# A change to a kernel

A Trainium2 kernel in raw Bass. Each change is traced through the code before it is run; then its result is given, and at the end why.

## The inputs

The reference program's inputs, by name, type and shape:

~~~text
L0_attn_Z_in: float32 [4, 256, 256]
L0_attn_A_l: float32 [32, 32]
L0_attn_r_l: float32 [1]
L0_attn_B_l: float32 [32, 32]
L0_attn_C_l: float32 [32, 32]
L0_ffn_rn_pre1: float32 [256]
L0_ffn_rn_pre2: float32 [256]
L0_ffn_rn_post1: float32 [256]
L0_ffn_rn_post2: float32 [256]
L0_ffn_rn_post: float32 [256]
L0_ffn_w_gate: float32 [256, 1024]
L0_ffn_w_up: float32 [256, 1024]
L0_ffn_w_down: float32 [1024, 256]
L0_ffn_router_w: float32 [256, 8]
L0_ffn_router_scale: float32 [256]
L0_ffn_per_expert_scale: float32 [8]
L0_ffn_we_gate: float32 [8, 256, 128]
L0_ffn_we_up: float32 [8, 256, 128]
L0_ffn_we_down: float32 [8, 128, 256]
L1_attn_w_dkv: float32 [128, 256]
L1_attn_w_q: float32 [256, 256]
L1_attn_w_uk: float32 [256, 128]
L1_attn_w_uv: float32 [256, 128]
L1_attn_w_o: float32 [256, 256]
L1_ffn_wg: float32 [256, 8]
L1_ffn_w1: float32 [8, 128, 256]
L1_ffn_w2: float32 [8, 256, 128]
~~~

## The kernel

This version passes the check below. Parts that the changes do not touch are left out, as marked.

~~~python
from collections import namedtuple
from contextlib import ExitStack
import concourse.bass as bass
from concourse import mybir
F32 = mybir.dt.float32
F32R = mybir.dt.float32r
U32 = mybir.dt.uint32
ALU = mybir.AluOpType
ACT = mybir.ActivationFunctionType
AX = mybir.AxisListType
P = 128
D = 256
TOKENS = 1024
TILES = TOKENS // P
BT = 4
BLK = BT * P
KC = D // P
E = 8
J0 = 8
U0 = J0 + E
U1 = E
LN_EPS = 1e-5
RMS_EPS = 1e-6
ROOT = float(D) ** -0.5
SA = 32
HEADS = 16
HD = D // HEADS
# ... lines 28 to 34 stand in the diff
TOP0 = 2
Z_RING = 3
BASE_OUT = 6
STAGES = ["ffn0", "attn0", "ffn0", "ffn1", "attn1", "ffn1"]
NORMS = [(0, 0), (0, 1), (1, 0), (2, 0), (1, 1), (2, 1), (3, 0), (3, 1), (4, 0), (4, 1), (5, 0), (5, 1)]
HOSTED = (1, 2)
BY_ACT = 7
WA = 2 * D + 2 * P + D + D + 2 * D
W_Q, W_C, W_K, W_V, W_O = 0, 2 * D, 3 * D, 4 * D, 5 * D
PAIRS = HEADS // 2
PAIR = 2 * HD
K_ROWS = 3 * PAIR
ONE_COL = K_ROWS + 4
GROUP = 4
TURN = 7
SUM = 14
OUT_STEPS = (28, 30, 33, 35, 37, 39)
V_STEPS = (25, 41)
LN_STEPS = (57, 61)
Z_STEP = 66
HALF = PAIRS // 2
SLOTS = 16
STACKED = 16 * 9
HALVES = SLOTS // HALF
Stage = namedtuple("Stage", "s kind p gap k before after d0 d1")
FAR = 3.0e38
NA = 3
N_SETUP = 6
def program(nc, x_in, w0, w1, wr, pre, posts, att0, r0, ident_in, cap_in, iota_in, wa, rows_in, bias_in, split_out, z_rows, y_rows,
            out,
            stages=STAGES):
    with ExitStack() as ctx:
# ... lines 67 to 70 left out
        ps = ctx.enter_context(nc.psum_tensor("ps", [P, 8, 512], F32))
# ... lines 72 to 92 left out
        ah = sb("ah", [P, NA, BLK], F32R)
        al = sb("al", [P, NA, BLK], F32R)
# ... lines 95 to 162 left out
        kh, kl = ah, al
# ... lines 164 to 172 left out
        oth, otl = [[t[:, i, :].rearrange("p (t c q) -> p t c q", t=2, c=KC) for t, i in ((a, 2), (a, 2), (a, 2), (q, 0))]
                    for a, q in ((ah, qh), (al, ql))]
# ... lines 175 to 251 left out
        zph_s = sem("slot_z_hi")
# ... lines 253 to 312 left out
        f0, norms = blocks["ffn0"], len(NORMS)
# ... lines 314 to 318 left out
        def zt_count(p):
            return sum(1 for st in plan for b in range(2) if norm(st, b) <= p)
        def norm(st, b):
            return st.p + b * st.gap
        def last_norm(p):
            return max(i for i in range(p) if NORMS[i][1] == NORMS[p][1])
        def x_count(fb):
            return [st.s for st in plan if st.kind == "ffn0" and st.k == fb // 2 * 2][0] + 1
        def hosted(fb):
            return fb - 1 if fb in HOSTED else None
        def pair(n):
            fb, v = divmod(n, U0)
            return fb > 0 and DENSE <= v < LAST
        def dense_unit(v):
            return v if v < DENSE else v - PAIRS0
        def pair_no(n):
            fb, v = divmod(n, U0)
            return PAIRS0 * (fb - 1) + v - DENSE
        def pair_tiles(n):
            return [t for t in (2 * (n % U0 - DENSE), 2 * (n % U0 - DENSE) + 1) if t < SLOT_TILES]
        def y_uses(n):
            return pair_no(n) // 2 + 1
        z_ring = stage[:, :, :].rearrange("p s d -> p (s d)").rearrange("p (r d) -> p r d", r=Z_RING)
        def z_pair(n):
            h, l = [w[:, BASE_OUT + n % 2, :].rearrange("p (c q) -> p c q", c=KC) for w in (w1_h, w1_l)]
            return h, l
        def z_slot(n):
            m = len(pair_tiles(n))
# ... lines 347 to 355 stand in the diff
            return dram[P * t[0]:P * (t[-1] + 1), :].rearrange("(t p) d -> p t d", p=P)
        FIN, HOST = 6, 9
        def units(st, b, kind):
            return {"ffn0": U0, "ffn1": U1}[kind] * ({"ffn0": st.d0, "ffn1": st.d1}[kind] + b * (st.kind == kind))
        def before(st, b):
            return st.kind if b else st.before
        attn1_p = [st.p for st in plan if st.kind == "attn1"][0]
        blocks_before_attn1 = [st.d1 for st in plan if st.kind == "attn1"][0] if "attn1" in stages else 0
        def prepare_at(st, b):
            return 5 if b == 0 and st.before != "ffn0" else 4
        last_ffn0 = max(st.s for st in plan if st.kind == "ffn0")
        WL = 4
        TK = 11
        PV_BANK = 5
        MISC_BANK, OUT_BANK = 6, 7
        def q_bank(b, m):
            return (3, 7 if b else 0)[m]
        def c_bank(b):
            return 2
        def k_bank(b, m):
            return ((1, MISC_BANK), (4, PV_BANK))[b][m]
        def v_bank(n):
            return OUT_BANK if n >= 2 else 2 + n
        def head(hd):
            return hd // 2 % SLOTS, hd % 2
        def pair_scores(gp):
            bank = ps[:, gp % 2, :]
# ... lines 383 to 388 left out
        def _(sp):
            def load_x(b):
                parts = 1 if b else 2
                for i in range(parts):
                    lo, hi = BT * b + BT * i // parts, BT * b + BT * (i + 1) // parts
                    sp.dma_start(x[:, lo:hi, :], x_in[P * lo:P * hi, :].rearrange("(t p) d -> p t d", p=P))\
                      .then_inc(x_in_s[2 * i + b], 16)
            def store(lo, hi):
                sp.dma_start(out[P * lo:P * hi, :].rearrange("(t p) d -> p t d", p=P), x[:, lo:hi, :]).then_inc(out_s, 16)
            def write(b, m, kind):
                hi, lo, hi_s, lo_s = ((qh, ql, qh_s, ql_s), (kh, kl, kh_s, kl_s))[kind]
                sp.wait_ge(hi_s, 2 * b + m + 1)
                sp.wait_ge(lo_s, 2 * b + m + 1)
                for i, src in enumerate((hi, lo)):
                    sp.dma_start(split_out[kind, i, b, P * m:P * (m + 1), :], src[:, m, :].bitcast(F32))\
                      .then_inc(written_s[kind][m], 16)
            def read(h):
# ... lines 406 to 416 left out
                for part, hl in enumerate((0, 0, 1)):
                    src = split_out[1, hl, b, rows, cols].rearrange("(a e r) q -> e r a q", e=2, r=HD)
                    for e in range(2):
                        r = PAIR * part + HD * e
                        sp.dma_start(ks[r:r + HD, slots, e, :].bitcast(F32), src[e]).then_inc(stack_s[i], 16)
            def load_weights(u):
                if u >= NST:
                    sp.wait_ge(w_lo, u - NST + 1)
                src, n = (w0[u], 3 * D) if u < U0 else (w1[u - U0], 2 * D)
                sp.dma_start(stage[:, u % NST, 0:n], src).then_inc(stage_s[u % NST], 16)
            def load_rows(n):
                q = pair_no(n)
                if n % U0 >= DENSE + Z_RING:
                    sp.wait_ge(ztp_ps, q - Z_RING + 1)
                sp.dma_start(z_slot(n), slot_rows(z_rows, n)).then_inc(zrow_s[q % Z_RING], 16)
            def store_rows(n):
                sp.wait_ge(y_s, pair_no(n) + 1)
                sp.dma_start(slot_rows(y_rows, n), y_slot(n)).then_inc(yrow_s[n % 2], 16)
            load_x(0)
            for u in range(U0):
                load_weights(u)
                if u == NST - 1:
                    load_x(1)
            sp.wait_ge(setup_rt, 1)
            sp.dma_start(z_rows.rearrange("(t p) d -> p t d", p=P),
                         tmp[:, 0:1, :].broadcast_to([P, SLOT_TILES, D])).then_inc(zero_in_s, 16)
            for fb in range(1, f0):
                later = [later_weights(fb, v) for v in range(DENSE)]
                later = [U0 + c for c in later if c is not None]
                if later:
                    sp.wait_ge(ztp_ps, PAIRS0 * (fb - 1))
                for u in later:
                    load_weights(u)
                sp.wait_ge(w_lo, later[-1] + 1 if later else U0)
                sp.wait_ge(scat_s, 16 * BT * TOP0 * fb)
                for i in range(Z_RING):
                    load_rows(U0 * fb + DENSE + i)
                for v in range(DENSE, LAST + 2):
                    if v + Z_RING < LAST:
                        load_rows(U0 * fb + v + Z_RING)
                    if v >= DENSE + 2:
# ... lines 458 to 465 stand in the diff
                sp.dma_start(wa_raw, wa).then_inc(wa_s, 16)
                sp.dma_start(bias[:, :], bias_in).then_inc(sel_in_s, 16)
                sp.dma_start(rows_raw, rows_in).then_inc(sel_in_s, 16)
                sp.wait_ge(pad_zero_s, 1)
                for part in range(3):
                    for e in range(2):
                        r = PAIR * part + HD * (1 - e)
                        sp.dma_start(ks[r:r + HD, :, e, :].bitcast(F32),
                                     pad[0:HD, 0:SEQ].bitcast(F32).rearrange("p (o q) -> p o q", o=1)
                                     .broadcast_to([HD, SLOTS, SEQ])).then_inc(zero_s, 16)
                sp.wait_ge(rows_s, 1)
                sp.dma_start(ks[K_ROWS:P, :, :, :].rearrange("p s e q -> p s (e q)").bitcast(F32),
                             pad[K_ROWS:P, :].bitcast(F32).rearrange("p (o q) -> p o q", o=1)
                             .broadcast_to([P - K_ROWS, SLOTS, 2 * SEQ])).then_inc(pad_s, 16)
                sp.wait_ge(zero_s, 6 * 16)
                for m, kind in ((0, 0), (1, 0), (0, 1), (1, 1)):
                    write(0, m, kind)
                for h in range(4):
                    read(h)
                for m, kind in ((0, 0), (0, 1), (1, 0), (1, 1)):
                    write(1, m, kind)
                for h in range(4, 8):
                    read(h)
            sp.wait_ge(x_s[0], len(stages))
            store(0, BT)
            sp.wait_ge(x_half_s, 1)
            store(BT, BT + 2)
# ... lines 493 to 496 left out
        def _(pool):
# ... lines 498 to 506 left out
            def ln_scale(p):
# ... lines 508 to 517 left out
                nc.gpsimd.tensor_scalar(zs_e[:, :], mv[:, :, 1], mul, add, ALU.mult, ALU.add).then_inc(zse_s, 1)
# ... lines 519 to 521 left out
                if p >= BY_ACT:
                    nc.gpsimd.tensor_scalar(mean_n[:, :], mv[:, :, 0], -1.0, None, ALU.mult).then_inc(mean_n_s, 1)
                nc.gpsimd.tensor_tensor(zs[:, :], zs_e[:, :], half[:, :], ALU.pow).then_inc(zs_s, 1)
                if p >= BY_ACT:
                    pool.wait_ge(mean_n_s, p - BY_ACT + 1)
                    pool.wait_ge(zs_s, p + 1)
                    nc.gpsimd.tensor_tensor(shift_z[:, :], mean_n[:, :], zs[:, :], ALU.mult).then_inc(shift_z_s, 1)
            def rms(i, squares, ready, fb, mul, add):
                pool.wait_ge(squares, fb + 1)
                nc.gpsimd.tensor_scalar(ssq_e[:, i, :], ssq[:, i, :], mul, add, ALU.mult, ALU.add).then_inc(rms_e_s, 1)
# ... lines 532 to 538 left out
            def hidden_lo(st, b):
                for c in range(U1):
                    n = U1 * (st.k + b) + c
                    slot = (U0 * f0 + n) % NA
# ... lines 543 to 547 left out
                    if n >= NA:
                        pool.wait_ge(down1_s, n - NA + 1)
                    nc.gpsimd.tensor_tensor(al[:, slot, :], act32[:, n % 2, :], ah[:, slot, :].bitcast(F32),
                                            ALU.subtract).then_inc(al1_s, 1)
                    if before(st, b) == "ffn0" and c == 2:
                        moe_rms(f0 - 1)
                        pool.wait_ge(comb_s, f0)
                    if before(st, b) == "ffn0" and c == 3:
                        sum_rms(f0 - 1)
# ... lines 557 to 601 left out
            for st in plan:
                for b in range(2):
                    if st.kind == "ffn1":
                        if before(st, b) == "ffn0":
                            gather_all(f0 - 1)
# ... lines 607 to 640 left out
        def _(pe):
            def split3(o, lh, ll, rh, rl, start, stop, **kw):
                pe.matmul(o, lh, rh, start=start, stop=False, **kw)
                pe.matmul(o, ll, rh, start=False, stop=False, **kw)
                return pe.matmul(o, lh, rl, start=False, stop=stop, **kw)
# ... lines 646 to 659 left out
            def logits_t(which, bank, first):
                if first:
                    pe.wait_ge(wr_split, 1)
                for kc in range(KC):
                    mm = split3(ps[:, bank, :], wr_h[:, which, kc, :], wr_l[:, which, kc, :],
# ... lines 665 to 671 left out
            def left_downs(st, b):
                if before(st, b) == "ffn0":
                    for i in (LAG, 1):
                        down0(units(st, b, "ffn0") - i)
                if before(st, b) == "ffn1":
                    for i in (LAG, 1):
# ... lines 678 to 689 left out
            def ups(n, g):
# ... lines 691 to 694 left out
                for kc in range(KC):
                    mm = split3(ps[:, 2 * (n % 2) + g, :], w0u_h[:, c, kc, g, :], w0u_l[:, c, kc, g, :],
# ... lines 697 to 702 left out
            def dense_block(st, b):
                for c in range(U0):
# ... lines 705 to 718 left out
                    if c >= LAG:
                        down0(c - LAG)
            def routed_block(st, b):
                fb = st.k + b
                a, host = hosted(fb), HOST
                for v in range(U0):
# ... lines 725 to 731 left out
                    if v == DENSE:
                        down0(n - LAG)
                        turn_rows(n + 1)
                        up_rows(n)
                    elif v == DENSE + 1:
                        down0(n - LAG)
                        turn_rows(n + 1)
                        turn_act(n - 1)
                        up_rows(n)
                    elif DENSE < v < LAST:
                        if v + 1 < LAST:
                            turn_rows(n + 1)
                        turn_act(n - 1)
                        up_rows(n)
                        down0(n - LAG)
                    elif v == LAST:
                        turn_act(n - 1)
                        ups(n, 0)
                        down0(n - LAG)
                        ups(n, 1)
                        down0(n - 1)
                    else:
                        ups(n, 0)
                        if v == 0:
                            pe.wait_ge(acc_s, E - 1)
                            if fb > 1:
                                pe.wait_ge(x_s[hosted(fb - 1)], 2)
                            logits(6, routed["ffn0", fb])
                        if v == 1:
                            ranks(fb)
                        if v == LAST + 1:
                            pe.wait_ge(y_s, PAIRS0 * fb)
                        ups(n, 1)
                        if LAG <= v < DENSE:
                            down0(n - LAG)
                    if v == 3:
                        load_table(fb)
                    if v == DENSE - 1:
                        turn_rows(n + 1)
                    if a is not None and v == host:
                        attn0_mt(a, 0)
                        attn0_px(a)
                    if a is not None and v == host + 1:
                        attn0_mt(a, 1)
                        attn0_scores(a, 0)
                    if a is not None and v == host + 2:
                        attn0_scores(a, 1)
                        attn0_out(a, 0)
            def ranks(fb):
                pe.wait_ge(sel_s, fb)
                if fb == 1:
                    pe.wait_ge(setup_rt, 6)
                pe.matmul(ps[:, 7, 0:BT * E], tri[:, :], sel_b[:, :, :].rearrange("p t e -> p (t e)"), start=True, stop=False,
                          skip_group_check=True)
                for t in range(BT):
                    one = sel_b[:, t:t + 1, :]
                    if t + 1 < BT:
                        pe.matmul(ps[:, 7, (t + 1) * E:BT * E].rearrange("p (t e) -> p t e", e=E), ones[:, :],
                                  one.broadcast_to([P, BT - 1 - t, E]), start=False, stop=False, skip_group_check=True)
                    mm = pe.matmul(ps[:, 7, BT * E:(BT + 1) * E], ones[:, :], sel_b[:, t, :], start=False,
                                   stop=t + 1 == BT, skip_group_check=True)
                mm.then_inc(rank_ps, 1)
            held = {}
            def load_table(fb):
                pe.wait_ge(table_s, fb)
                held[fb] = nc.values_load_multi_w_load_instructions(
                    tile_e[0:1, 0:SLOT_TILES], engines=[mybir.EngineType.PE], min_val=0, max_val=E - 1,
                    skip_runtime_bounds_check_because="the table is clamped to the experts on the chip")[1]
            def turn_rows(n):
                q = pair_no(n)
                pe.wait_ge(zrow_s[q % Z_RING], 16 * (q // Z_RING + 1))
                if n % U0 == DENSE:
                    pe.wait_ge(prod_s, n - 1)
                else:
# ... lines 806 to 812 stand in the diff
                q, (hi, lo) = pair_no(n), z_pair(n)
                pe.wait_ge(zph_s, q + 1)
                pe.wait_ge(zpl_s, q + 1)
                pe.wait_ge(prod_s, n - 1 if n % U0 == DENSE else n)
# ... lines 817 to 823 stand in the diff
                pe.wait_ge(prod_s, n + 1)
                if n % U0 >= DENSE + 2:
# ... lines 826 to 832 stand in the diff
                q = pair_no(n)
                if n % U0 > DENSE:
# ... lines 835 to 841 stand in the diff
                fb, v = divmod(n, U0)
                pe.wait_ge(ah_s, n + 1)
                pe.wait_ge(al_s, n + 1)
                if pair(n):
                    down_rows(n)
                    return
                c = dense_unit(v) if fb else v
                if c == 0 and fb:
                    pe.wait_ge(acc_s, E)
                    pe.wait_ge(dn_s, fb)
                if c == J0 and "attn0" in stages:
                    pe.wait_ge(a0_set, 3)
                if c == J0:
                    pe.wait_ge(tk, TK * routed["ffn0", fb] + 1)
                if c == J0 + 1:
                    pe.wait_ge(dn_s, fb + 1)
                if c >= J0 + 2:
                    pe.wait_ge(acc_s, c - J0 - 1)
                base = 4 if c < J0 or (c - J0) % 2 else 6
                for t in range(BT):
                    o = ps[:, base + t // 2, (t % 2) * D:(t % 2 + 1) * D]
                    start = (c == 0 and t % 2 == 0) if c < J0 else True
                    mm = split3(o, ah[:, n % NA, t * P:(t + 1) * P], al[:, n % NA, t * P:(t + 1) * P],
                                w0d_h[:, c, :], w0d_l[:, c, :], start, c >= J0 - 1, skip_group_check=c < J0)
                mm.then_inc(down_s, 1)
            def ffn1(st):
                k = st.k
                for b in range(2):
                    for c in range(U1):
                        n, fb = U1 * (k + b) + c, k + b
                        last_out = before(st, b) == "attn1"
                        if c == 0:
# ... lines 874 to 878 left out
                            if before(st, b) == "ffn0":
                                pe.wait_ge(prod_s, U0 * f0)
                            if fb:
                                pe.wait_ge(tk, TK * routed["ffn1", fb - 1] + 1)
                            logits_t(1, 3, not f0)
# ... lines 884 to 894 left out
                        for kc in range(KC):
                            mm = split3(ps[:, n % 3, :], w1_h[:, c, kc * P:(kc + 1) * P], w1_l[:, c, kc * P:(kc + 1) * P],
# ... lines 897 to 900 left out
                        if c >= LAG:
                            down1(n - LAG)
            def down1(n):
                c, slot = n % U1, (U0 * f0 + n) % NA
                pe.wait_ge(al1_s, n + 1)
                if f0 or n >= 2:
                    pe.wait_ge(acc_s, E + n - 1)
                if n == 1:
                    pe.wait_ge(dn_s, f0)
                if "attn1" in stages and n == U1 * 2:
                    pe.wait_ge(yt_s, 8)
                for t in range(BT):
                    mm = split3(ps[:, 6 - 2 * (n % 2) + t // 2, (t % 2) * D:(t % 2 + 1) * D],
                                ah[:, slot, t * P:(t + 1) * P], al[:, slot, t * P:(t + 1) * P],
# ... lines 915 to 962 left out
            def project_q(b, m):
                if b and m == 0:
                    pe.wait_ge(v_s, 2)
                for kc in range(KC):
                    w = W_Q + kc * D + m * P
                    mm = split3(ps[:, q_bank(b, m), :], wa_h[:, w:w + P], wa_l[:, w:w + P], zh[:, kc, :], zl[:, kc, :],
                                kc == 0, kc == KC - 1)
                mm.then_inc(q_ps, 1)
            def project_c(b):
                if b:
                    pe.wait_ge(v_s, 1)
                for kc in range(KC):
                    w = W_C + kc * P
                    mm = split3(ps[:, c_bank(b), :], wa_h[:, w:w + P], wa_l[:, w:w + P], zh[:, kc, :], zl[:, kc, :],
                                kc == 0, kc == KC - 1)
                mm.then_inc(c_ps, 1)
            def project_k(b, m):
# ... lines 980 to 985 left out
                split3(ps[:, k_bank(b, m), :], wa_h[:, w:w + P], wa_l[:, w:w + P], ch[:, :], cl[:, :], True, True)\
                    .then_inc(k_ps, 1)
            def project_v(n):
# ... lines 989 to 996 left out
                for i in range(2):
                    t = 2 * (n % 2) + i
                    mm = split3(ps[:, v_bank(n), i * D:(i + 1) * D], ch[:, t * P:(t + 1) * P],
# ... lines 1000 to 1083 left out
            def out_project(n, t):
                pe.wait_ge(oth_s, 2 * n + t + 1)
                pe.wait_ge(otl_s, 2 * n + t + 1)
                for kc in range(KC):
                    w = W_O + kc * D
                    mm = split3(ps[:, out_bank(n, t), 0:D], oth[n][:, t, kc, :], otl[n][:, t, kc, :],
# ... lines 1090 to 1127 left out
            last = st._replace(before=st.kind, d0=f0, d1=blocks["ffn1"])
            left_downs(last, 0)
        @block.scalar
        def _(act):
            def weights_hi(u):
                act.wait_ge(stage_s[u % NST], 16 * (u // NST + 1))
                raw = stage[:, u % NST, :]
                if u < U0:
                    if u == 0:
                        act.wait_ge(pre_s, 16)
                    for kc in range(KC):
                        nc.scalar.activation(w0u_h[:, u, kc, :, :], raw[:, kc * D:(kc + 1) * D], ACT.Copy,
                                             scale=pre_c[:, int(u >= J0), kc:kc + 1])
                    nc.scalar.activation(w0d_h[:, u, :], raw[:, 2 * D:3 * D], ACT.Copy).then_inc(w_hi, 1)
                else:
                    nc.scalar.activation(w1_h[:, u - U0, :], raw[:, 0:2 * D], ACT.Copy).then_inc(w_hi, 1)
            def normalise(p):
                b = NORMS[p][1]
                act.wait_ge(shift_z_s, p - BY_ACT + 1)
                act.wait_ge(zt_s, KC * zt_count(last_norm(p)))
                for t in range(BT):
                    a = nc.scalar.activation(z2[:, b, t, :], x[:, BT * b + t, :], ACT.Identity, bias=shift_z[:, t:t + 1],
                                             scale=zs[:, t:t + 1])
                a.then_inc(z_s, 1)
            def z_hi(p):
                for kc in range(KC):
                    act.wait_ge(zt_s, KC * (zt_count(p) - 1) + kc + 1)
                    nc.scalar.activation(zh[:, kc, :], ps[:, kc, :], ACT.Copy).then_inc(zh_s, 1)
            def squares(i, src, wait, before, done):
                act.wait_ge(*wait)
                if before[1]:
                    act.wait_ge(*before)
                for t in range(BT):
                    a = nc.scalar.activation(sq[:, t, :], src(t), ACT.Square, accum_out=ssq[:, i, t:t + 1])
                a.then_inc(done, 1)
            def logits_t_out(n, bank):
                act.wait_ge(lgt_ps_s, n + 1)
                nc.scalar.activation(lgt, ps[0:E, bank, :], ACT.Copy).then_inc(lgt_s, 1)
            def exps(n):
                act.wait_ge(lsh_s, n + 1)
                nc.scalar.activation(lex[:, :, :], lsh[:, :, :], ACT.Exp).then_inc(lex_s, 1)
            def gelu(n):
                act.wait_ge(gu_s, n + 1)
                if n >= 2:
                    act.wait_ge(prod_s, n - 1)
# ... lines 1173 to 1179 stand in the diff
            def act_hi(n):
# ... lines 1181 to 1187 stand in the diff
                if n >= NA:
                    act.wait_ge(down_s, n - NA + 1)
                nc.scalar.activation(dst, src, ACT.Copy).then_inc(ah_s, 1)
            def rows_hi(n):
# ... lines 1192 to 1198 stand in the diff
                    act.wait_ge(x_s[(n // U0 - 1) % 2], x_count(n // U0 - 1))
# ... lines 1200 to 1206 stand in the diff
                act.wait_ge(gate_s, fb)
                nc.scalar.activation(macc[:, t, :], macc[:, t, :], ACT.Copy, scale=gate_w[:, fb % 2, t, 0:1])\
                  .then_inc(scaled_s, 1)
            def dense_squares(fb):
                squares(0, lambda t: ps[:, 4 + t // 2, (t % 2) * D:(t % 2 + 1) * D],
                        (down_s, U0 * (fb + 1) if fb else J0), (csq_s, fb), dsq_s)
            def moe_squares(fb):
                squares(1, lambda t: macc[:, t, :], (mc_s, BT * fb) if fb else (acc_s, E), (dsq_s, fb + 1), msq_s)
            def sum_squares(fb):
                squares(2, lambda t: comb[:, t, :], (comb_s, fb + 1), (msq_s, fb + 1), csq_s)
            def left_hi(st, b):
                if before(st, b) == "ffn0":
                    act_hi(units(st, b, "ffn0") - 1)
            def ffn0(st):
                for b in range(2):
                    (routed_block if st.k + b else dense_block)(st, b)
            def dense_block(st, b):
                for c in range(U0):
                    if c == 0:
                        z_hi(norm(st, b))
                        weights_hi(1)
                    if c + 2 < U0:
                        weights_hi(c + 2)
                    if c:
                        act_hi(c - 1)
                    if c == 2:
                        logits_t_out(routed["ffn0", 0], 6)
# ... lines 1234 to 1236 left out
                    if c == J0 + 1:
                        dense_squares(0)
            def routed_block(st, b):
                fb = st.k + b
                a, host = hosted(fb), HOST
                for v in range(U0):
# ... lines 1243 to 1258 left out
                    if v == DENSE:
                        act_hi(n - 1)
                        rows_hi(n + 1)
                    elif v:
                        if pair(n + 1):
                            if v >= DENSE:
                                rows_hi(n + 1)
                        act_hi(n - 1)
                    if v == LAST:
                        y_out(n - 2)
                    gelu(n)
                    if v == DENSE - 1:
                        rows_hi(n + 1)
                    if DENSE + 2 <= v < LAST:
                        y_out(n - 2)
                    if v == LAST:
# ... lines 1275 to 1284 left out
            def ffn1(st):
                p, k = st.p, st.k
                for b in range(2):
                    for c in range(U1):
                        n, fb = U1 * (k + b) + c, k + b
                        if c == 0:
# ... lines 1291 to 1297 left out
                            if before(st, b) == "ffn0":
                                dense_squares(f0 - 1)
                        act.wait_ge(h1_s, n + 1)
                        if n >= NA:
                            act.wait_ge(down1_s, n - NA + 1)
                        if n >= 2:
                            act.wait_ge(al1_s, n - 1)
                        elif n == 0 and f0:
                            act.wait_ge(al_s, U0 * f0)
# ... lines 1307 to 1309 left out
                        nc.scalar.activation(ah[:, (U0 * f0 + n) % NA, :], ps[:, n % 3, :], ACT.Relu).then_inc(ah1_s, 1)
                        if c == (1 if before(st, b) == "ffn0" else 2):
                            exps(routed["ffn1", fb])
                        if before(st, b) == "ffn0" and c in (1, 2):
                            for t in range(2):
                                scale_first(f0 - 1, 2 * (c - 1) + t)
                        if before(st, b) == "ffn0" and c == 2:
                            moe_squares(f0 - 1)
                        if before(st, b) == "ffn0" and c == 3:
                            sum_squares(f0 - 1)
                        if c == prepare_at(st, b) + 1 and p + b + 1 < norms:
                            normalise(p + b + 1)
                        if fb == 1 and c == 2 and "attn1" in stages:
                            act.wait_ge(wa_s, 16)
                            nc.scalar.activation(wa_h[:, :], wa_raw, ACT.Copy).then_inc(wah_s, 1)
                        if fb == 1 and c == 4 and "attn1" in stages:
                            act.wait_ge(sel_in_s, 32)
                            nc.scalar.activation(pad[K_ROWS:P, :], rows_raw, ACT.Copy).then_inc(rows_s, 1)
            def q_hi(b, m):
# ... lines 1329 to 1331 left out
                nc.scalar.activation(qh[:, m, :], ps[:, q_bank(b, m), :], ACT.Copy, scale=-(HD ** -0.5)).then_inc(qh_s, 1)
            def c_hi(b):
                act.wait_ge(c_ps, b + 1)
                nc.scalar.activation(ch[:, :], ps[:, c_bank(b), :], ACT.Copy).then_inc(ch_s, 1)
            def k_hi(b, m):
# ... lines 1337 to 1339 left out
                nc.scalar.activation(kh[:, m, :], ps[:, k_bank(b, m), :], ACT.Copy).then_inc(kh_s, 1)
            def v_out(n):
# ... lines 1342 to 1346 left out
                nc.scalar.activation(va[:, t:t + 2, :, 0:HD], ps[:, v_bank(n), :].rearrange("p (t h d) -> p t h d", t=2, d=HD),
                                     ACT.Copy).then_inc(v_s, 1)
# ... lines 1349 to 1385 left out
            def shift_out(g):
# ... lines 1387 to 1390 left out
                nc.scalar.activation(qs[K_ROWS:P, slot:slot + 2, :],
                                     ps[K_ROWS:P, 2, :].rearrange("p (a q) -> p a q", a=2), ACT.Copy).then_inc(sht_s, 1)
# ... lines 1393 to 1398 left out
            def out_t(g):
# ... lines 1400 to 1402 left out
                nc.scalar.activation(ot[g // 4 % 2][:, g % 4, :], ps[:, PV_BANK, g % 2 * SEQ:(g % 2 + 1) * SEQ], ACT.Copy).then_inc(ot_s, 1)
            def out_hi(n, t):
                act.wait_ge(o2_ps, 2 * n + t + 1)
                nc.scalar.activation(oth[n][:, t, :, :].rearrange("p c q -> p (c q)"), ps[:, out_bank(n, t), 0:D], ACT.Copy)\
                  .then_inc(oth_s, 1)
            def attn0_mt(a, i):
                act.wait_ge(mt_ps_s, 2 * a + i + 1)
                nc.scalar.activation(mt[:, i, :, :], ps[:, 7, :], ACT.Copy).then_inc(mt_s, 1)
# ... lines 1411 to 1426 left out
        def _(dve):
# ... lines 1428 to 1430 left out
            def weights_lo(u):
                dve.wait_ge(w_hi, u + 1)
                raw = stage[:, u % NST, :]
                if u < U0:
                    for kc in range(KC):
                        V.scalar_tensor_tensor(w0u_l[:, u, kc, :, :].rearrange("p g m -> p (g m)"), raw[:, kc * D:(kc + 1) * D],
                                               pre_c[:, int(u >= J0), kc:kc + 1],
                                               w0u_h[:, u, kc, :, :].rearrange("p g m -> p (g m)").bitcast(F32),
                                               ALU.mult, ALU.subtract)
# ... lines 1440 to 1444 left out
            def router_weights():
# ... lines 1446 to 1448 left out
                for kc in range(KC):
                    V.tensor_scalar(wr_raw[:, 0, kc, :], wr_raw[:, 0, kc, :], pre_c[:, 2, kc:kc + 1], ROOT,
                                    ALU.mult, ALU.mult).then_inc(step, 1)
# ... lines 1452 to 1473 left out
            def normalise(p):
# ... lines 1475 to 1483 left out
                for t in range(BT):
                    i = V.tensor_scalar(z2[:, b, t, :], x[:, BT * b + t, :], mv[:, t, 0:1], zs[:, t:t + 1],
                                        ALU.subtract, ALU.mult)
# ... lines 1487 to 1519 left out
            def expert_weights(n, kind, slot):
                dve.wait_ge(lex_s, n + 1)
                tdone()
                tstep(V.tensor_tensor(em[:, :, :], lex[:, :, :], selm[:, :, :], ALU.mult))
# ... lines 1524 to 1528 left out
                tstep(V.tensor_tensor(gs[:, :, :], em[:, :, :], erec[:, :].rearrange("p (t o) -> p t o", o=1)
                                      .broadcast_to([P, BT, E]), ALU.mult))
                tdone()
                if kind == "ffn0":
                    pes = post_b[:, 3 * D:3 * D + E].rearrange("p (o e) -> p o e", o=1).broadcast_to([P, BT, E])
                    tstep(V.tensor_tensor(aff[:, slot, :, :], gs[:, :, :], pes, ALU.mult))
                else:
# ... lines 1536 to 1540 left out
                    tstep(V.scalar_tensor_tensor(aff[:, slot, :, :], gs1[:, :, :], 0.5, selm[:, :, :], ALU.mult, ALU.mult))
                assert steps["tk"] == TK * (n + 1)
            def accumulate(sums, ready, count, total, e, base, slot, n_tk):
                dve.wait_ge(ready, count)
                if e == 0:
                    dve.wait_ge(tk, n_tk)
                if total:
                    dve.wait_ge(acc_s, total)
                for t in range(BT):
                    o = ps[:, base + t // 2, (t % 2) * D:(t % 2 + 1) * D]
                    a = aff[:, slot, t, e:e + 1]
                    if e == 0:
                        i = V.tensor_scalar(sums[:, t, :], o, a, None, ALU.mult)
                    else:
                        i = V.scalar_tensor_tensor(sums[:, t, :], o, a, sums[:, t, :], ALU.mult, ALU.add)
                i.then_inc(acc_s, 1)
            def acc0(n):
                fb, c = divmod(n, U0)
                if c < J0 or fb:
                    return
                e = c - J0
                accumulate(macc, down_s, n + 1, e, e, 6 if e % 2 == 0 else 4, 0, TK * (routed["ffn0", 0] + 1))
            def product(n):
                dve.wait_ge(gelu_s, n + 1)
                if n >= 2:
                    dve.wait_ge(ah_s, n - 1)
                    dve.wait_ge(al_s, n - 1)
                if pair(n):
# ... lines 1569 to 1575 stand in the diff
                     .then_inc(prod_s, 1)
            def act_lo(n):
                dve.wait_ge(ah_s, n + 1)
                if n >= NA:
# ... lines 1580 to 1593 stand in the diff
                steps["rt"] = steps.get("rt", 0) + 1
            def rdone():
                dve.wait_ge(rt, steps["rt"])
            def chosen():
                return eq[:, :, :, 0:TOP0].rearrange("p t e r -> p t r e")
            def select(fb):
                tdone()
                if fb > 1:
                    dve.wait_ge(rank_ps, fb - 1)
                V.tensor_copy(sel_b[:, :, :], selm[:, :, :]).then_inc(sel_s, 1)
            def places(fb):
                dve.wait_ge(rank_ps, fb)
                if fb == 1:
                    dve.wait_ge(setup_rt, 6)
                count = ps[:, 7, BT * E:(BT + 1) * E].rearrange("p (e o) -> p e o", o=1)
                rstep(V.tensor_tensor(r_gt[:, :, :], count.broadcast_to([P, E, BT]),
                                      thresholds.rearrange("p (o k) -> p o k", o=1).broadcast_to([P, E, BT]), ALU.is_gt))
                rdone()
                rstep(V.tensor_reduce(r_nt[:, :], r_gt[:, :, :], AX.X, ALU.add))
                rdone()
                rstep(V.tensor_tensor(r_lt[:, :, :], lower[:, :, :],
                                      r_nt[:, :].rearrange("p (o e) -> p o e", o=1).broadcast_to([P, E, E]), ALU.mult))
                rdone()
                rstep(V.tensor_reduce(r_base[:, :], r_lt[:, :, :], AX.X, ALU.add))
                rdone()
                rstep(V.tensor_tensor(r_pos[:, :, :], ps[:, 7, 0:BT * E].rearrange("p (t e) -> p t e", e=E),
                                      r_base[:, :].rearrange("p (o e) -> p o e", o=1).broadcast_to([P, BT, E]), ALU.add))
                rdone()
                rstep(V.tensor_tensor(r_sel[:, :, :, :], chosen(),
                                      r_pos[:, :, :].rearrange("p t (o e) -> p t o e", o=1)
                                      .broadcast_to([P, BT, TOP0, E]), ALU.mult))
# ... lines 1625 to 1631 left out
                rstep(V.scalar_tensor_tensor(r_end[:, :], r_nt[0:1, :], float(P), r_base[0:1, :], ALU.mult, ALU.add))
# ... lines 1633 to 1642 left out
            def gates(fb):
                tdone()
                rstep(V.tensor_tensor(r_sel[:, :, :, :], chosen(),
                                      aff[:, fb % 2, :, :].rearrange("p t (o e) -> p t o e", o=1)
                                      .broadcast_to([P, BT, TOP0, E]), ALU.mult))
                rdone()
                V.tensor_reduce(gate_w[:, fb % 2, :, :], r_sel[:, :, :, :], AX.X, ALU.add).then_inc(gate_s, 1)
            def combine(fb, t):
                dve.wait_ge(gath_s[t], 16 * TOP0 * fb)
                dve.wait_ge(scaled_s, BT * (fb - 1) + t + 1)
                V.scalar_tensor_tensor(macc[:, t, :], tmp[:, t, :], gate_w[:, fb % 2, t, 1:2], macc[:, t, :],
                                       ALU.mult, ALU.add).then_inc(mc_s, 1)
            def dense_norm(fb):
# ... lines 1656 to 1658 left out
                for t in range(BT):
                    i = V.scalar_tensor_tensor(comb[:, t, :], ps[:, 4 + t // 2, (t % 2) * D:(t % 2 + 1) * D],
                                               rinv[:, 0, t:t + 1], post_b[:, 0:D], ALU.mult, ALU.mult)
                i.then_inc(dn_s, 1)
            def moe_norm(fb):
# ... lines 1664 to 1669 left out
                for t in range(BT):
                    i = V.scalar_tensor_tensor(tmp[:, t, :], macc[:, t, :], rinv[:, 1, t:t + 1],
                                               post_b[:, D:2 * D], ALU.mult, ALU.mult)
# ... lines 1673 to 1675 left out
            def finish0(fb, b):
                dve.wait_ge(rc_s, fb + 1)
                dve.wait_ge(comb_s, fb + 1)
                for t in range(BT):
                    i = V.scalar_tensor_tensor(tmp[:, t, :], comb[:, t, :], rinv[:, 2, t:t + 1],
                                               post_b[:, 2 * D:3 * D], ALU.mult, ALU.mult)
# ... lines 1682 to 1700 left out
            def dense_block(st, b):
                for c in range(U0):
# ... lines 1703 to 1723 left out
                    if c == J0 + 2:
                        dense_norm(0)
            def routed_block(st, b):
                fb = st.k + b
                a, host = hosted(fb), HOST
                for v in range(U0):
# ... lines 1730 to 1742 left out
                    if v == DENSE:
                        act_lo(n - 1)
                        rows_lo(n + 1)
                    elif v:
                        if pair(n + 1) and v >= DENSE:
# ... lines 1748 to 1758 left out
                    if v == DENSE - 1:
# ... lines 1760 to 1769 left out
                    if v == LAST:
# ... lines 1771 to 1786 left out
            def ffn1(st):
                p, k = st.p, st.k
                for b in range(2):
                    for c in range(U1):
# ... lines 1791 to 1813 left out
                        if c == 1 and after_ffn0:
                            dense_norm(f0 - 1)
                        if c in (1, 2) and after_ffn0:
                            for t in range(2):
                                combine(f0 - 1, 2 * (c - 1) + t)
                        if c == 3 and after_ffn0:
                            moe_norm(f0 - 1)
                        if c == 4 and after_ffn0:
                            finish0(f0 - 1, 1)
# ... lines 1823 to 1830 left out
            def acc1(n):
# ... lines 1832 to 1839 left out
                for t in range(BT):
                    xt = x[:, BT * b + t, :]
                    i = V.scalar_tensor_tensor(xt, ps[:, base + t // 2, (t % 2) * D:(t % 2 + 1) * D],
                                               aff[:, b, t, e:e + 1], xt, ALU.mult, ALU.add)
# ... lines 1844 to 1849 left out
            def q_lo(b, m):
# ... lines 1851 to 1853 left out
                V.scalar_tensor_tensor(ql[:, m, :], ps[:, q_bank(b, m), :], -(HD ** -0.5), qh[:, m, :].bitcast(F32),
                                       ALU.mult, ALU.subtract).then_inc(ql_s, 1)
# ... lines 1856 to 1924 left out
            def shift_hi(g):
                m, hi, lo = shifts(g)
# ... lines 1927 to 1931 left out
                V.tensor_copy(hi.bitcast(F32R), m).then_inc(shh_s, 1)
            def shift_lo(g):
                m, hi, lo = shifts(g)
                dve.wait_ge(shh_s, g + 1)
                V.tensor_tensor(lo, m, hi, ALU.subtract).then_inc(shl_s, 1)
            def out_norm(n, t):
# ... lines 1938 to 1944 left out
                V.tensor_tensor(on[:, t, :].rearrange("p (h d) -> p h d", d=HD), o[:, :, 0:HD],
                                rec[:, t, :].rearrange("p (h o) -> p h o", o=1).broadcast_to([P, HEADS, HD]),
                                ALU.mult).then_inc(on_s, 1)
# ... lines 1948 to 1960 left out
            def attn0_setup():
                dve.wait_ge(const_s, 16 * N_SETUP)
                for t in range(2):
                    i = V.tensor_scalar(m0[:, t, :], ident[:, :], r0c[:, 0:1], None, ALU.mult)
# ... lines 1965 to 1990 left out
def kernel(**inputs):
# ... lines 1992 to 1996 left out
    dense = [f[n].reshape(KC, P, J0, P) for n in ("w_gate", "w_up")]
# ... lines 1998 to 2000 left out
    down = np.concatenate([f["w_down"].reshape(J0, P, D), f["we_down"]])
# ... lines 2002 to 2032 left out
    split_out = nc.dram_tensor("split_out", (2, 2, 2, D, BLK), F32, kind="Internal").ap()
# ... lines 2034 to 2037 left out
~~~

## The check

Each version is built for the chip and then run in the instruction-level simulator with its race detector on. The run must end, and the outputs must be finite and agree with the reference within bounds. A version can fail by a data race, a semaphore race, a deadlock, NaN or inf, wrong values, a read of memory that it has not written, or a refusal by the build. The simulator fills memory that was never written with NaN and refuses most reads of bytes that still belong to an earlier tile.

## Change 1, to the kernel above

~~~diff
--- before.py
+++ after.py
@@ -28,7 +28,7 @@
 SLOT = 32
 SEQ = 256
 LAG = 2
-DENSE = 6
+DENSE = 5
 LAST = U0 - (J0 - DENSE)
 PAIRS0 = LAST - DENSE
 SLOT_TILES = 2 * PAIRS0 - 1
@@ -347,9 +347,13 @@
             return z_ring[:, pair_no(n) % Z_RING, 0:m * D].rearrange("p (t d) -> p t d", t=m)
         def y_slot(n):
             return tmp[:, 2 * (n % 2):2 * (n % 2) + len(pair_tiles(n)), :]
+        z_bank, u_bank = [2 * (DENSE % 2) + i for i in range(2)]
+        at_bank, y_bank = [2 - 2 * (DENSE % 2) + i for i in range(2)]
         def later_weights(fb, v):
-            if fb >= f0 - 2 and 2 <= v < 5:
-                return v - 2 + 3 * (fb - f0 + 2)
+            if fb == f0 - 2 and 1 <= v < 4:
+                return v - 1
+            if fb == f0 - 1 and 2 <= v < 4:
+                return v + 1
             return dense_unit(v) if fb == f0 - 1 and v >= LAST else None
         def slot_rows(dram, n):
             t = pair_tiles(n)
@@ -458,8 +462,10 @@
                         store_rows(U0 * fb + v - 2)
                     if v == LAST - 1 and fb == f0 - 1:
                         sp.wait_ge(ztp_ps, PAIRS0 * fb)
-                        load_weights(U0 + DENSE)
-                        load_weights(U0 + DENSE + 1)
+                        for c in range(DENSE, J0 - 1):
+                            load_weights(U0 + c)
+                    if v == LAST + 1 and fb == f0 - 1:
+                        load_weights(U0 + J0 - 1)
             if "attn1" in stages:
                 for b in range(2):
                     sp.wait_ge(x_s[b], last_ffn0 + 1)
@@ -806,7 +812,7 @@
                     pe.wait_ge(zpl_s, q)
                 for kc in range(KC):
                     for j in range(len(pair_tiles(n))):
-                        mm = pe.transpose(ps[:, 0, kc * 2 * P + j * P:kc * 2 * P + (j + 1) * P],
+                        mm = pe.transpose(ps[:, z_bank, kc * 2 * P + j * P:kc * 2 * P + (j + 1) * P],
                                           z_slot(n)[:, j, kc * P:(kc + 1) * P], ident[:, :])
                 mm.then_inc(ztp_ps, 1)
             def up_rows(n):
@@ -817,7 +823,7 @@
                 for j, t in enumerate(pair_tiles(n)):
                     e = bass.ds(held[n // U0][t] + J0, 1)
                     for kc in range(KC):
-                        mm = split3(ps[:, 1, j * D:(j + 1) * D], hi[:, kc, j * P:(j + 1) * P], lo[:, kc, j * P:(j + 1) * P],
+                        mm = split3(ps[:, u_bank, j * D:(j + 1) * D], hi[:, kc, j * P:(j + 1) * P], lo[:, kc, j * P:(j + 1) * P],
                                     w0u_h[:, e, kc, :, :], w0u_l[:, e, kc, :, :], kc == 0, kc == KC - 1)
                 mm.then_inc(gu_s, 1)
             def turn_act(n):
@@ -826,7 +832,7 @@
                     pe.wait_ge(ah_s, n - 1)
                     pe.wait_ge(al_s, n - 1)
                 for j in range(len(pair_tiles(n))):
-                    mm = pe.transpose(ps[:, 2, (n % 2) * D + j * P:(n % 2) * D + (j + 1) * P],
+                    mm = pe.transpose(ps[:, at_bank, (n % 2) * D + j * P:(n % 2) * D + (j + 1) * P],
                                       act32[:, n % 2, j * P:(j + 1) * P], ident[:, :])
                 mm.then_inc(at_ps, 1)
             def down_rows(n):
@@ -835,7 +841,7 @@
                     pe.wait_ge(y_s, q)
                 for j, t in enumerate(pair_tiles(n)):
                     e = bass.ds(held[n // U0][t] + J0, 1)
-                    mm = split3(ps[:, 3, j * D:(j + 1) * D], ah[:, n % NA, j * P:(j + 1) * P],
+                    mm = split3(ps[:, y_bank, j * D:(j + 1) * D], ah[:, n % NA, j * P:(j + 1) * P],
                                 al[:, n % NA, j * P:(j + 1) * P], w0d_h[:, e, :], w0d_l[:, e, :], True, True)
                 mm.then_inc(down_s, 1)
             def down0(n):
@@ -1173,7 +1179,7 @@
                 if pair(n):
                     m = len(pair_tiles(n))
                     nc.scalar.activation(gel[:, n % 2, 0:m * P].rearrange("p (t h) -> p t h", t=m),
-                                         ps[:, 1, 0:m * D].rearrange("p (t g h) -> p t g h", t=m, g=2)[:, :, 0, :],
+                                         ps[:, u_bank, 0:m * D].rearrange("p (t g h) -> p t g h", t=m, g=2)[:, :, 0, :],
                                          ACT.Gelu_apprx_tanh).then_inc(gelu_s, 1)
                 else:
                     nc.scalar.activation(gel[:, n % 2, :], ps[:, 2 * (n % 2), :], ACT.Gelu_apprx_tanh).then_inc(gelu_s, 1)
@@ -1181,7 +1187,7 @@
                 if pair(n):
                     act.wait_ge(at_ps, pair_no(n) + 1)
                     w = P * len(pair_tiles(n))
-                    dst, src = ah[:, n % NA, 0:w], ps[:, 2, (n % 2) * D:(n % 2) * D + w]
+                    dst, src = ah[:, n % NA, 0:w], ps[:, at_bank, (n % 2) * D:(n % 2) * D + w]
                 else:
                     act.wait_ge(prod_s, n + 1)
                     dst, src = ah[:, n % NA, :], act32[:, n % 2, :]
@@ -1192,7 +1198,7 @@
                 act.wait_ge(ztp_ps, pair_no(n) + 1)
                 w = P * len(pair_tiles(n))
                 nc.scalar.activation(z_pair(n)[0][:, :, 0:w],
-                                     ps[:, 0, :].rearrange("p (c q) -> p c q", c=KC)[:, :, 0:w], ACT.Copy).then_inc(zph_s, 1)
+                                     ps[:, z_bank, :].rearrange("p (c q) -> p c q", c=KC)[:, :, 0:w], ACT.Copy).then_inc(zph_s, 1)
             def y_out(n):
                 act.wait_ge(down_s, n + 1)
                 if n % U0 == DENSE:
@@ -1200,7 +1206,7 @@
                 if pair_no(n) >= 2:
                     act.wait_ge(yrow_s[n % 2], 16 * (y_uses(n) - 1))
                 m = len(pair_tiles(n))
-                nc.scalar.activation(y_slot(n), ps[:, 3, 0:m * D].rearrange("p (t d) -> p t d", t=m), ACT.Copy)\
+                nc.scalar.activation(y_slot(n), ps[:, y_bank, 0:m * D].rearrange("p (t d) -> p t d", t=m), ACT.Copy)\
                   .then_inc(y_s, 1)
             def scale_first(fb, t):
                 act.wait_ge(gath_s[t], 16 * TOP0 * fb)
@@ -1569,7 +1575,7 @@
                     m = len(pair_tiles(n))
                     V.tensor_tensor(act32[:, n % 2, 0:m * P].rearrange("p (t h) -> p t h", t=m),
                                     gel[:, n % 2, 0:m * P].rearrange("p (t h) -> p t h", t=m),
-                                    ps[:, 1, 0:m * D].rearrange("p (t g h) -> p t g h", t=m, g=2)[:, :, 1, :], ALU.mult)\
+                                    ps[:, u_bank, 0:m * D].rearrange("p (t g h) -> p t g h", t=m, g=2)[:, :, 1, :], ALU.mult)\
                      .then_inc(prod_s, 1)
                 else:
                     V.tensor_tensor(act32[:, n % 2, :], gel[:, n % 2, :], ps[:, 2 * (n % 2) + 1, :], ALU.mult)\
@@ -1580,14 +1586,14 @@
                     dve.wait_ge(down_s, n - NA + 1)
                 if pair(n):
                     w = P * len(pair_tiles(n))
-                    dst, src, hi = al[:, n % NA, 0:w], ps[:, 2, (n % 2) * D:(n % 2) * D + w], ah[:, n % NA, 0:w]
+                    dst, src, hi = al[:, n % NA, 0:w], ps[:, at_bank, (n % 2) * D:(n % 2) * D + w], ah[:, n % NA, 0:w]
                 else:
                     dst, src, hi = al[:, n % NA, :], act32[:, n % 2, :], ah[:, n % NA, :]
                 V.tensor_tensor(dst, src, hi.bitcast(F32), ALU.subtract).then_inc(al_s, 1)
             def rows_lo(n):
                 dve.wait_ge(zph_s, pair_no(n) + 1)
                 w, (hi, lo) = P * len(pair_tiles(n)), z_pair(n)
-                V.tensor_tensor(lo[:, :, 0:w], ps[:, 0, :].rearrange("p (c q) -> p c q", c=KC)[:, :, 0:w],
+                V.tensor_tensor(lo[:, :, 0:w], ps[:, z_bank, :].rearrange("p (c q) -> p c q", c=KC)[:, :, 0:w],
                                 hi[:, :, 0:w].bitcast(F32), ALU.subtract).then_inc(zpl_s, 1)
             def rstep(i):
                 i.then_inc(rt, 1)
~~~

### Trace

1. The hunks in order.
- `DENSE` 6 to 5. This gives LAST = 16 - 3 = 13, PAIRS0 = 8 and SLOT_TILES = 15. Pairs sit at v = 5..12, dense units at v = 0..4 and 13..15.
- `z_bank, u_bank` = 2, 3 and `at_bank, y_bank` = 0, 1. `later_weights` gives w1 units 0,1,2 at v = 1,2,3 of fb = f0-2, and units 3,4 at v = 2,3 of fb = f0-1.
- SP loads w1 units 5,6 at v = LAST-1 and unit 7 at v = LAST+1, through `stage`.
- PE hunks: `turn_rows` bank 0 to 2, `up_rows` 1 to 3, `turn_act` 2 to 0, `down_rows` 3 to 1.
- ACT hunks: `gelu`, `act_hi`, `rows_hi`, `y_out` read the same new banks.
- DVE hunks: `product`, `act_lo`, `rows_lo` do the same.

2. Shapes and indices. SLOT_TILES is unchanged at 15, so `z_rows`, `tile_e` and the last pair's single tile keep their sizes. `dense_unit` gives 0..4, then 13-8 = 5, 6, 7, so all eight dense units are named. `pair_no` = 8(fb-1)+v-5. At v = 5, n is odd and the pair number even. Uses of one `n % 2` still step by two pairs, so `y_uses` = q//2+1 still counts `yrow_s[n % 2]` correctly.

3. Banks entering the pairs. Can `turn_rows(5)` at PE v = 4 write bank 2 too early? Unit v = 3 used banks 2,3. `pe.wait_ge(prod_s, n - 1)` requires its product, and v = 4 uses banks 0,1. `up_rows(5)` has the same wait for bank 3. `turn_act(5)` waits `prod_s, n + 1`, so v = 4's product has left bank 0, and also bank 1 before the first `down_rows`.

4. Middle trip, v = 8: turn_rows(9) in bank 2, turn_act(7) in bank 0 at half 1, up_rows(8) in bank 3, down0(6) in bank 1. At v = 9 turn_act(8) takes the other half of bank 0. Its `prod_s, n + 1` wait follows gelu(8), which stands behind act_hi(7) in ACT's strict FIFO. The halves alternate, and all four roles keep distinct banks.

5. Banks leaving the pairs. At v = 13 the ups need banks 2,3. up_rows(12) waited `zph_s` and `zpl_s`, which releases bank 2; turn_act(12) waits prod_s for pair 12, which releases bank 3. At v = 14 the ups need banks 0,1. down0(12) waited ah_s and al_s, releasing bank 0, and `if v == LAST + 1: pe.wait_ge(y_s, PAIRS0 * fb)` releases bank 1 before `ups(n, 1)`. The parity swap holds.

6. Late weights. The two ffn0 stages have two blocks each, so f0 = 4. fb = 2 loads 16,17,18; fb = 3 loads 19,20; then 21,22,23. No unit is missing or doubled. The loads of 21 and 22 at fb = 3 wait for all pairs' transposes, `ztp_ps, PAIRS0 * fb`, before reusing `stage`. Unit 7's load is behind store_rows(12), which needs y_out(12), and down0(12) is issued at v = 13, before unit 7 is wanted at v = 15. w1 slots 6,7 hold `z_pair`; their last readers are up_rows(12) and up_rows(11), and units 6,7 are converted at v = 14,15 after gelu(13) has seen the later `gu_s`. NST's definition and the exact position of the conversions are left out.

7. The downs on PE, counted by hand for fb = 1 (n = 16+v). The `else` branch has `if LAG <= v < DENSE: down0(n - LAG)`.
- v = 2,3,4: down0 of units 0,1,2.
- v = 5: down0(3). v = 6: down0(4).
- v = 7..12: down0(5)..down0(10).
- v = 13 (`v == LAST`): down0(n - LAG) is unit 11 and down0(n - 1) is unit 12.
- v = 14: `else` branch, and 14 < 5 is false, so none. Unit 12 is already done.
- v = 15: `else` branch, 15 < 5 is false, none.
- After the block: `for i in (LAG, 1)` in `left_downs` gives units 14 and 15.
Who issues down0 of unit 13? Under DENSE = 6, LAST was 14. v = 14 issued units 12 and 13, v = 15 needed none, and the two leftovers were 14 and 15, so the sum was complete. Now there is one more dense unit after LAST, and v = 15 should issue n - 2 = 13, but no printed line does. Lines 725 to 731 are left out. They stand ahead of the branch; the whole branch that chooses the downs is printed and the diff does not alter it.

8. What the missing down does. Block 0 gives down_s = 16 (dense_block uses `c >= LAG`, plus leftovers). Block 1 gives 15 more, ending at 31. Do earlier waits stop first? act_hi(31) needs `down_s >= 29`, and 16 + 13 = 29 is reached by down0 of unit 12, so it passes. Then down0(30) and down0(31) find ah_s and al_s and bring down_s to 31. act_hi(32), if reached, needs 30.
`dense_squares(1)` waits `(down_s, U0 * (fb + 1))` = 32. The next increment would come from down0(32), unit c = 0 of block 2. That first does `pe.wait_ge(dn_s, fb)` with fb = 2, which requires dense_norm(1). dense_norm scales by `rinv[:, 0, ...]`, made from the sums of squares of dense_squares(1). Its own wait lines are left out, but the pool's `rms` waits `squares, fb + 1` on that chain. So PE waits for DVE, DVE for pool, pool for ACT, and ACT for down_s = 32, which only PE can post. The cycle closes.

9. Could the cycle be escaped with wrong sums instead? Only if dense_norm(1) ran without its squares, which the `rms` chain does not suggest. Even then unit 13's share of the dense sum would be absent, a value fault. The wait is met first.

10. Operands. The new bank numbers are Python integers 0..3. PE transposes and matmuls write PSUM; ACT and DVE read it; `product` and `act_lo` each take one PSUM input beside an SBUF one. Nothing there is illegal.

11. Weighing. The bank swap, the slot parities and the weight reload all hold. The schedule of `down0` does not: with LAST = 13 unit 13 of every routed block has no down projection, down_s stays at 31 after block 1, and the wait for 32 and the wait `dn_s >= 2` block each other on every schedule. The remaining doubt is the seven unseen lines at 725. The forecast is a deadlock, ahead of wrong values.

Verdict before the run: it deadlocks (chance of passing: 7 in 100).

### Result

The version deadlocked.

~~~text
DeadlockException: Deadlock detected!
simulate(): machine quiescent with 31 timeline(s) still parked — deadlock:
  core 0 I-124: parked on SemWait { wait: SyncWait { sync_type: semaphore, id: 113, ant_name: Some("weights_lo"), wait_mode: sem_ge_imm, wait_value: Some(17), wait_reg: None }, receive_overhead_ns: 0 }
  core 0 I-2456: parked on SemWait { wait: SyncWait { sync_type: semaphore, id: 126, ant_name: Some("prod_ready"), wait_mode: sem_ge_imm, wait_value: Some(33), wait_reg: None }, receive_overhead_ns: 29 }
  core 0 I-455: parked on SemWait { wait: SyncWait { sync_type: semaphore, id: 141, ant_name: Some("dense_squares"), wait_mode: sem_ge_imm, wait_value: Some(2), wait_reg: None }, receive_overhead_ns: 35 }
~~~

## Trying a fix

Steps 7 and 8 found it: unit 13 has no `down0`, so `down_s` stops at 31. The excerpt shows three of 31 waits: `dense_squares` stays below 2, `prod_ready` below 33 and, likely downstream, `weights_lo` below 17. The `else` branch must issue unit 13 at v = 15.

~~~diff
--- before.py
+++ after.py
@@ -769,5 +769,5 @@
                             pe.wait_ge(y_s, PAIRS0 * fb)
                         ups(n, 1)
-                        if LAG <= v < DENSE:
+                        if LAG <= v < DENSE or v >= LAST + LAG:
                             down0(n - LAG)
                     if v == 3:
~~~

With LAST = 13 and LAG = 2 the added condition holds only at v = 15, where `down0(n - LAG)` is unit 13. Every routed block then gives 16 increments, with units 14 and 15 left to `left_downs`. Its operands come from `act_hi` and `act_lo` one trip earlier, and its sums go to banks 4 and 5, away from the ups in 2 and 3. A second fault in left-out conversion or row lines could still show, but the printed bank and stage orders hold. Chance of passing: 77 in 100.

The patched version passed the check.

The pass confirms the count: unit 13 gets its down at v = 15, and no second fault appeared; the patched version was not run on a chip. The patch cures the fault and gives up no part of the change. The cause's "must issue unit 13 at v = 15" is too strong: `down0(13)` after the ups of v = 14 would also supply it. That `act_lo` runs one trip earlier rests on left-out lines.

## Why change 1 failed

The code's own arithmetic decides the case: a wait for 32 cannot pass when 31 increments are reachable. Before the change `LAST + LAG` was 16, equal to `U0`: the only trip after `LAST` was v = 15, and its lagged unit, 13, had already had its down at v = `LAST`. The Trainium skill's page "Debugging Trainium Hangs" lists unsatisfiable semaphore waits as a cause of hangs.

On a chip. The same count would leave the engines waiting, so it would hang too (not run).

The trace in hindsight. The forecast was right. Step 7 decided it: no down for unit 13. Step 8's totals recount correctly: 29 for act_hi(31), then 31 against a wait for 32.

Step 8 is wrong that down0(32) first waits for `dn_s`: the printed `down0` waits for `ah_s`, `al_s` and `acc_s` before it. Steps 8 and 11 close the cycle through `dn_s` >= 2 at down0(32). The message prints no such wait, and its `prod_ready` >= 33 suggests that PE stopped earlier, likely at the wait of a later unit's ups, whose lines are left out. That link, the place of `dense_squares(1)` and the lines ahead of the branch rested on unseen code, as did step 6's conversion times.

The runs indicate that the left-out lines issue no down for unit 13: the version without it stalled, and the patched version passed with one added. The patched version leaves the bank swap untouched, and its run raised no fault over it.

To carry over. When a constant moves the boundary between phases of a software-pipelined loop, list every unit whose lagged step each branch issues, the tail included, and compare the total with the largest semaphore value awaited.
